# A change to a kernel

A Trainium2 kernel in Tile for eight cores. Each change is traced through the code before it is run; then its result is given, and at the end why.

## The inputs

From the reference program:

~~~python
kernel_name = 'mk_early_fusion_d1_tok_img512_r4_da2184'
~~~

The reference program's inputs, by name, type and shape, before any split over the cores:

~~~text
x: bfloat16 [16, 3, 224, 224]
txt: bfloat16 [16, 128, 128]
L0_tok_W: bfloat16 [128, 2352]
L0_tok_b: bfloat16 [128]
L0_tok_class_token: bfloat16 [1, 128]
L0_tok_pos_embed: bfloat16 [65, 128]
L0_attn_Wqk: bfloat16 [128, 256]
L0_attn_bqk: bfloat16 [256]
L0_attn_lepe_w: bfloat16 [128, 1, 3]
L0_attn_lepe_b: bfloat16 [128]
L0_ffn_gate_w: bfloat16 [8, 128]
L0_ffn_biases: bfloat16 [8]
L0_ffn_w1: bfloat16 [8, 128, 256]
L0_ffn_w3: bfloat16 [8, 128, 256]
L0_ffn_w2: bfloat16 [8, 256, 128]
L0_ffn_sw1: bfloat16 [128, 256]
L0_ffn_sw3: bfloat16 [128, 256]
L0_ffn_sw2: bfloat16 [256, 128]
~~~

## The kernel

This version passes the check below.

~~~python
import ml_dtypes
import numpy as np
from concourse import bass, mybir
from concourse.libnrt import PhysicalAddress, get_dma_mask_from_physical, physical_to_logical_core_id
BF = mybir.dt.bfloat16
F32 = mybir.dt.float32
ACT = mybir.ActivationFunctionType
ALU = mybir.AluOpType
ENG = mybir.EngineType
D = (0, 1, 0, 0, 2)
CH = ((0, 226), (226, 386))
TOK = (6, 7)
ORDER = (
    "G.8.1.0 G.5.0.1 G.0.1.2 G.6.1.3 TH..0. S.5.0. U.8.1.4 G.1.0.5 S.0.1. G.7.0.1 S.1.0. U.8.0.2 S.8.1. "
    "G.2.1.5 S.6.1. CT..0.0 H.8.1. S.7.0. L.0.0.3 CC..0. L.1.0.4 C.8.0. T.8.1. X.0.0. G.0.0.1 S.2.1. G.1.1.0 "
    "G.8.0.2 X.1.0. S.0.0. U.0.0.5 U.0.1.3 S.8.0. G.2.0.1 H.0.0. U.1.0.4 S.1.1. P.8.0. U.1.1.2 H.0.1. S.2.0. "
    "G.4.0.0 G.7.1.5 H.1.0. C.1.1. T.0.0. G.6.0.1 S.7.1. P.1.1. X.2.0. G.4.1.3 S.4.0. T.8.0. G.3.0.2 S.6.0. "
    "X.3.0. U.2.0.4 T.1.1. S.3.0. U.3.0.5 X.4.0. G.3.1.0 C.2.0. T.0.1. U.4.0.1 X.5.0. C.3.0. U.4.1.2 P.2.0. "
    "U.2.1.4 H.4.0. T.1.0. S.3.1. U.5.0.5 C.2.1. X.6.0. U.5.1.0 T.4.0. X.7.0. S.4.1. P.3.0. U.6.0.1 H.5.0. "
    "U.3.1.4 U.7.0.3 C.3.1. H.6.0. T.2.0. T.5.0. P.2.1. T.3.0. H.7.0. U.7.1.5 T.6.0. P.3.1. H.4.1. C.7.1. "
    "G.5.1.4 T.7.0. S.5.1. T.2.1. T.4.1. EA..0. P.7.1. U.6.1.1 T.3.1. H.5.1. TA..0.3 H.6.1. YA..0. T.5.1. "
    "T.7.1. EB..0. T.6.1. TB..0. YB..0."
)
N = 193
NP = 194
NT = 2 * N
def input_shard_spec():
    ax = ("core_a", "core_b", "hbm")
    return {"x": (ax, None, None, None), "txt": (ax, None, None)}
def _chip(arm):
    first = int(arm) % 128 // 8 * 8
    return range(first, first + 8)
def _root_of(arm):
    rank = arm.logical % 8
    zero = arm.logical - rank
    return rank, next(p for p in _chip(arm) if physical_to_logical_core_id(p, arm.node_id_4) == zero)
def _tables():
    inv = 1.0 / 10000.0 ** (np.arange(8) / 8.0)
    ang = np.outer(np.arange(N), inv)
    cos, sin = np.cos(ang), np.sin(ang)
    cp = np.arange(128)
    s, h, j = cp // 64, (cp // 8) % 8, cp % 8
    sgn = np.where(s == 0, -1.0, 1.0)[:, None]
    cosT, sinT = cos[:, j].T, sin[:, j].T * sgn
    mask = (h[:, None] == (cp // 16)[None, :]).astype(np.float64)
    jj = np.arange(64) % 8
    ctab = np.zeros((128, 6, 64))
    for z, rows in enumerate((slice(65, 193), slice(0, 65))):
        n = len(cos[rows])
        ctab[:n, 3 * z] = cos[rows][:, jj]
        ctab[:n, 3 * z + 1] = -sin[rows][:, jj]
        ctab[:n, 3 * z + 2] = sin[rows][:, jj]
    f = lambda cols: np.concatenate(cols, 1).astype(ml_dtypes.bfloat16)
    return f([ctab.reshape(128, 384)]), f([mask, cosT, sinT])
def kernel(tc, ins, outs):
    nc = tc.nc
    out = outs[0]
    groups = [list(range(8))]
    t1, t2 = _tables()
    t1_d = nc.inline_tensor(t1, name="t1")
    t2_d = nc.inline_tensor(t2, name="t2")
    with (
        tc.tile_pool(name="sb", bufs=1) as sp,
        tc.tile_pool(name="wk", bufs=3) as wp,
        tc.tile_pool(name="ps", bufs=6, space=bass.MemoryType.PSUM) as pp,
        tc.tile_pool(name="po", bufs=1, space=bass.MemoryType.PSUM) as po,
        tc.manual_schedule(engines={ENG.PE, ENG.Activation, ENG.DVE, ENG.Pool, ENG.SP}),
    ):
        def bank(shape, dt=F32, nm="bk"):
            return pp.tile(list(shape), dt, name=nm, tag="bk")
        def sb(shape, dt, nm):
            return sp.tile(list(shape), dt, name=nm)
        nc.scalar.preload_act_table_set("natural_log_exp_and_others")
        txt = sb([128, 256], BF, "txt")
        nc.sync.dma_start(out=txt[:], in_=ins["txt"].rearrange("b (p t) c -> (b p) (t c)", t=2))
        W = sb([128, 2352], BF, "W")
        nc.scalar.dma_start(out=W[:], in_=ins["L0_tok_W"][:, :])
        X = sb([84, 4160], BF, "X")
        Wqk = sb([128, 256], BF, "Wqk")
        def load_x(eng, b, c):
            eng.dma_start(
                out=X[c * 28:(c + 1) * 28, b * 2048:(b + 1) * 2048].rearrange("p (h w) -> p h w", w=256),
                in_=bass.AP(ins["x"], (b * 3 + c) * 50176 - 32 * b, [[224, 28], [6272, 8], [1, 256]]),
            )
        load_x(nc.sync, 0, 0)
        load_x(nc.scalar, 0, 1)
        load_x(nc.sync, 0, 2)
        nc.scalar.dma_start(out=Wqk[:], in_=ins["L0_attn_Wqk"][:, :])
        load_x(nc.sync, 1, 0)
        load_x(nc.sync, 1, 1)
        load_x(nc.sync, 1, 2)
        T1 = sb([128, 384], BF, "T1")
        nc.sync.dma_start(out=T1[:], in_=t1_d[:, :])
        T2 = sb([128, 514], BF, "T2")
        nc.sync.dma_start(out=T2[:], in_=t2_d[:, :])
        w1 = sb([128, 9, 256], BF, "w1")
        w3 = sb([128, 9, 256], BF, "w3")
        w2 = sb([128, 9, 2, 128], BF, "w2")
        nc.sync.dma_start(out=w1[:, 8], in_=ins["L0_ffn_sw1"][:, :])
        nc.sync.dma_start(out=w3[:, 8], in_=ins["L0_ffn_sw3"][:, :])
        nc.sync.dma_start(out=w2[:, 8], in_=ins["L0_ffn_sw2"].rearrange("(p t) d -> p t d", t=2))
        nc.sync.dma_start(out=w1[:, 0:8], in_=ins["L0_ffn_w1"][:].rearrange("e d h -> d e h"))
        nc.sync.dma_start(out=w3[:, 0:8], in_=ins["L0_ffn_w3"][:].rearrange("e d h -> d e h"))
        nc.sync.dma_start(out=w2[:, 0:8], in_=ins["L0_ffn_w2"][:].rearrange("e (p t) d -> p e t d", t=2))
        idf = sb([128, 128], F32, "idf")
        nc.gpsimd.memset(idf[:], 0.0)
        nc.gpsimd.affine_select(
            out=idf[:], in_=idf[:], pattern=[[-1, 128]], compare_op=ALU.not_equal, fill=1.0, base=0, channel_multiplier=1
        )
        onesm = sb([128, 128], BF, "onesm")
        nc.vector.memset(onesm[:], 1.0 / 128.0)
        zer = sb([128, 512], BF, "zer")
        nc.vector.memset(zer[:].bitcast(F32), 0.0)
        bqk = sb([2, 256], BF, "bqk")
        nc.vector.memset(bqk[:], 1.0)
        idb = sb([128, 128], BF, "idb")
        nc.vector.tensor_copy(idb[:], idf[:])
        cen = sb([128, 128], BF, "cen")
        nc.vector.tensor_tensor(cen[:], idb[:], onesm[:], ALU.subtract)
        swp = sb([128, 128], BF, "swp")
        nc.vector.tensor_copy(swp[:, 0:64], idb[:, 64:128])
        nc.vector.tensor_copy(swp[:, 64:128], idb[:, 0:64])
        ones = sb([128, 512], BF, "ones")
        nc.vector.memset(ones[:], 1.0)
        epsL = sb([128, 1], F32, "epsL")
        nc.vector.memset(epsL[:], 1e-5)
        epsD = sb([128, 1], F32, "epsD")
        nc.vector.memset(epsD[:], N * 1e-6)
        onef = sb([1, 1], F32, "onef")
        nc.vector.memset(onef[:], 1.0)
        neg1 = sb([128, 1], F32, "neg1")
        nc.vector.memset(neg1[:], -1.0)
        nc.gpsimd.dma_start(out=bqk[0:1], in_=ins["L0_attn_bqk"][:].unsqueeze(0))
        rows = sb([75, 128], BF, "rows")
        lbr = sb([1, 128], BF, "lbr")
        nc.gpsimd.dma_start(out=lbr[:], in_=ins["L0_attn_lepe_b"][:].unsqueeze(0))
        nc.gpsimd.dma_start(out=rows[65:66], in_=ins["L0_tok_b"][:].unsqueeze(0))
        nc.gpsimd.dma_start(out=rows[66:67], in_=ins["L0_tok_class_token"][:, :])
        nc.gpsimd.dma_start(out=rows[0:65], in_=ins["L0_tok_pos_embed"][:, :])
        nc.gpsimd.dma_start(out=rows[67:75], in_=ins["L0_ffn_gate_w"][:, :])
        lw = sb([128, 3], BF, "lw")
        nc.gpsimd.dma_start(out=lw[:], in_=ins["L0_attn_lepe_w"].rearrange("c o k -> c (o k)"))
        gb = sb([97, 8], BF, "gb")
        nc.gpsimd.dma_start(out=gb[:], in_=ins["L0_ffn_biases"][:].unsqueeze(0).broadcast_to([97, 8]))
        lwf = sb([128, 3], F32, "lwf")
        dg = sb([128, 3, 128], BF, "dg")
        mask, cosT, sinT = T2[:, 0:128], T2[:, 128:128 + N], T2[:, 321:321 + N]
        ctab = T1[:].rearrange("p (k f) -> p k f", k=6)
        A = lambda dt, nm: sb([128, 2, NP], dt, nm)
        hT, hTb, hc, sq, lnv, rstd = A(F32, "hT"), A(BF, "hTb"), A(F32, "hc"), A(BF, "sq"), A(F32, "lnv"), A(F32, "rstd")
        xlo, xn, xnb, qe, q, qc, qs = A(BF, "xlo"), A(F32, "xn"), A(BF, "xnb"), A(F32, "qe"), A(BF, "q"), A(BF, "qc"), A(BF, "qs")
        h2b, hc2, sq2 = A(BF, "h2b"), A(F32, "hc2"), A(BF, "sq2")
        ln2, rs2 = A(F32, "ln2"), A(F32, "rs2")
        lnd, rec, md0, att = sb([97, 4, 8], F32, "lnd"), sb([97, 4, 8], F32, "rec"), sb([128, 2, 8], BF, "md0"), sb([97, 2, 2, 128], BF, "att")
        for a in (q, qc, qs):
            nc.gpsimd.memset(a[:, :, N:NP], 1.0)
        x2, h2 = sb([128, 2, N], BF, "x2f"), sb([128, 2, N], F32, "h2f")
        recv = [sb([128, 8, 256], BF, f"recv{b}") for b in range(2)]
        yos = [po.tile([128, 512], F32, name=f"yo{b}") for b in range(2)]
        yof = yos[0][:]
        yts = [yos[i][:, 0:hi - lo] for i, (lo, hi) in enumerate(CH)]
        rows_ = [(hi - lo) // 2 for lo, hi in CH]
        yo1 = yos[0][:rows_[1], 0:256].rearrange("p (i d) -> p i d", i=2)
        kvp = yos[1][:, 0:256].rearrange("p (b d) -> p b d", b=2)
        Wq = sb([128, 128], BF, "Wq")
        bq = sb([2, 128], BF, "bq")
        Wk = Wqk[:, 128:256].rearrange("p (h s j) -> p s h j", s=2, j=8)
        bk = bqk[:, 128:256].rearrange("p (h s j) -> p s h j", s=2, j=8)
        def dummy(k, n=512):
            for _ in range(k):
                nc.tensor.matmul(yof[:, :n], lhsT=onesm[:], rhs=zer[:, :n], start=True, stop=True)
        def ln_a(lo, hi):
            n = hi - lo
            sl = slice(lo, hi)
            cm = bank([128, 2, 2, n], nm="cm")
            nc.tensor.matmul(cm[:, 0], lhsT=cen[:], rhs=hTb[:, :, sl], start=True, stop=True)
            nc.tensor.matmul(cm[:, 1], lhsT=onesm[:], rhs=hTb[:, :, sl], start=True, stop=True)
            nc.scalar.activation(sq[:, :, sl], cm[:, 0], ACT.Square)
            return cm[:, 1]
        def ln_b(lo, hi):
            sl = slice(lo, hi)
            vp = bank([128, 2, hi - lo], nm="vp")
            nc.tensor.matmul(vp[:], lhsT=onesm[:], rhs=sq[:, :, sl], start=True, stop=True)
            nc.scalar.activation(lnv[:, :, sl], vp[:], ACT.Ln, bias=epsL[:])
        def ln_c(lo, hi):
            sl = slice(lo, hi)
            nc.scalar.activation(rstd[:, :, sl], lnv[:, :, sl], ACT.Exp, scale=-0.5)
        def centre(lo, hi, src, mp):
            sl = slice(lo, hi)
            nc.vector.tensor_tensor(hc[:, :, sl], src[:, :, sl], mp, ALU.subtract)
        def biases(n):
            kp = bank([128, 2, 128], nm="kp")
            qp = bank([128, 2, n], nm="qp")
            for b in range(2):
                nc.tensor.matmul(kp[:n, b], lhsT=ones[0:2, :n], rhs=bk, start=b == 0, stop=False, skip_group_check=True)
            nc.tensor.matmul(qp[:], lhsT=bq[:], rhs=ones[0:2, 0:2 * n].rearrange("p (b n) -> p b n", b=2), start=True, stop=False, skip_group_check=True)
            return kp, qp
        def norm(lo, hi):
            sl = slice(lo, hi)
            nc.vector.tensor_tensor(xnb[:, :, sl], hc[:, :, sl], rstd[:, :, sl], ALU.mult)
            nc.gpsimd.tensor_tensor(xn[:, :, sl], hc[:, :, sl], rstd[:, :, sl], ALU.mult)
            nc.gpsimd.tensor_tensor(xlo[:, :, sl], xn[:, :, sl], xnb[:, :, sl], ALU.subtract)
        def attn_a(lo, hi, kp, qp):
            n = hi - lo
            sl = slice(lo, hi)
            for b in range(2):
                nc.tensor.matmul(kp[:n, b], lhsT=xnb[:, b, sl], rhs=Wk, start=False, stop=True, skip_group_check=True)
            nc.tensor.matmul(qp[:], lhsT=Wq[:], rhs=xnb[:, :, sl], start=False, stop=True, skip_group_check=True)
            vps = bank([128, 2, 128], BF, nm="vps")
            for b in range(2):
                nc.tensor.transpose(vps[:n, b], xnb[:, b, sl], idb[:])
            return vps
        def attn_b(lo, hi, kp, qp, vps, mid=lambda: None, late=lambda f: f()):
            n = hi - lo
            sl = slice(lo, hi)
            first = lo > 0
            ke = wp.tile([128, 2, 128], F32, name="ke")
            k = wp.tile([128, 2, 128], BF, name="k")
            v = wp.tile([128, 2, 128], BF, name="v")
            kc = wp.tile([128, 2, 128], BF, name="kc")
            ks = wp.tile([128, 2, 128], BF, name="ks")
            ti = 0 if first else 3
            nc.scalar.activation(ke[:n], kp[:n], ACT.Exp, bias=neg1[:n])
            mid()
            nc.scalar.activation(qe[:, :, sl], qp[:], ACT.Exp, bias=neg1[:])
            late(lambda: nc.scalar.copy(v[:n], vps[:n]))
            nc.vector.scalar_tensor_tensor(k[:n], ke[:n], 1.0, kp[:n], ALU.min, ALU.max)
            nc.gpsimd.tensor_tensor(
                ks[:n, :, 64:128], k[:n, :, 0:64], ctab[:n, ti + 2].unsqueeze(1).broadcast_to([n, 2, 64]), ALU.mult)
            return k, kc, ks, v
        def attn_b2(lo, hi, qp, k, kc, ks, v):
            n = hi - lo
            sl = slice(lo, hi)
            ti = 0 if lo > 0 else 3
            nc.vector.tensor_tensor(
                kc[:n].rearrange("p b (s f) -> p (b s) f", s=2), k[:n].rearrange("p b (s f) -> p (b s) f", s=2),
                ctab[:n, ti].unsqueeze(1).broadcast_to([n, 4, 64]), ALU.mult)
            nc.vector.tensor_tensor(
                ks[:n, :, 0:64], k[:n, :, 64:128], ctab[:n, ti + 1].unsqueeze(1).broadcast_to([n, 2, 64]), ALU.mult)
            if lo == 0:
                nc.vector.scalar_tensor_tensor(q[:, :, sl], qe[:, :, sl], 1.0, qp[:], ALU.min, ALU.max)
        def text_q(qp):
            nc.vector.scalar_tensor_tensor(q[:, :, 65:N], qe[:, :, 65:N], 1.0, qp[:], ALU.min, ALU.max)
        def attn_c(lo, hi, k, kc, ks, v):
            n = hi - lo
            sl = slice(lo, hi)
            first = lo > 0
            st = dict(skip_group_check=True)
            for b in range(2):
                nc.tensor.matmul(ksp[:, b:b + 1], lhsT=k[:n, b], rhs=ones[:n, 0:1], start=first and b == 0, stop=not first, **st)
            for b in range(2):
                nc.tensor.matmul(kvp[:, b], lhsT=kc[:n, b], rhs=v[:n, b], start=first and b == 0, stop=False, **st)
            for b in range(2):
                nc.tensor.matmul(kvp[:, b], lhsT=ks[:n, b], rhs=v[:n, b], start=False, stop=not first, **st)
        def rope_w(lo, hi):
            n = hi - lo
            sl = slice(lo, hi)
            qw = bank([128, 2, n], nm="qw")
            nc.tensor.matmul(qw[:], lhsT=swp[:], rhs=q[:, :, sl], start=True, stop=True)
            cT = cosT[:, sl].unsqueeze(1).broadcast_to([128, 2, n])
            sT = sinT[:, sl].unsqueeze(1).broadcast_to([128, 2, n])
            nc.gpsimd.tensor_tensor(qc[:, :, sl], q[:, :, sl], cT, ALU.mult)
            return qw, sT
        def rope_q(lo, hi, qw, sT):
            nc.vector.tensor_tensor(qs[:, :, lo:hi], qw[:], sT, ALU.mult)
        def tap(k, lo, hi):
            for part in (xnb, xlo):
                for b in B2:
                    nc.tensor.matmul(acc[b][:, lo:hi], lhsT=dg[:, k], rhs=part[:, b, lo + k - 1:hi + k - 1], start=False, stop=True, skip_group_check=True)
        Wf = W[:].bitcast(F32).rearrange("p (c j) -> p c j", j=14)
        Xv = X[:].rearrange("p (b r) -> p b r", b=2)[:, :, 0:2048].rearrange("p b (h w) -> p b h w", w=256)
        wts = []
        def w_turn(g):
            m = min(4, 14 - 4 * g)
            wps = bank([84, 4, 128], nm="wps")
            for t in range(m):
                nc.tensor.transpose(wps[:, t], Wf[:, :, 4 * g + t], idf[:])
            wt = sb([84, 4, 128], F32, f"wt{g}")
            wts.append((m, wt, wps))
        def w_evac(g, eng):
            m, wt, wps = wts[g]
            if eng == "v":
                nc.vector.tensor_copy(wt[:, :m], wps[:, :m])
            else:
                nc.scalar.copy(wt[:, :m], wps[:, :m])
        B2 = range(2)
        md = sb([128, 2, 128], BF, "md")
        maskb = mask.unsqueeze(1).broadcast_to([128, 2, 128])
        dummy(4)
        tp = bank([128, 2, 128], BF)
        for t in range(2):
            nc.tensor.transpose(tp[:, t], txt[:, 128 * t:128 * t + 128], idb[:])
        dummy(1)
        nc.vector.tensor_copy(hTb[:, :, 65:N].rearrange("c b (p t) -> c b p t", t=2), tp[:].rearrange("c t (b p) -> c b p t", b=2))
        perm = lambda o, i: nc.vector.tensor_copy(
            o.rearrange("p (s h j) -> p s h j", s=2, j=8), i.rearrange("p (h s j) -> p s h j", s=2, j=8))
        mp = ln_a(65, N)
        centre(65, N, hTb, mp)
        dummy(1)
        ln_b(65, N)
        perm(Wq[:], Wqk[:, 0:128])
        perm(bq[:], bqk[:, 0:128])
        for g in range(4):
            w_turn(g)
        w_evac(0, "s")
        ln_c(65, N)
        rp = bank([128, 75], BF, nm="rp")
        rT = sb([128, 75], F32, "rT")
        posT, bT, clsT, gT = rT[:, 0:65], rT[:, 65:66], rT[:, 66:67], rT[:, 67:75]
        pe = bank([128, 2, 8, 8], nm="pe")
        def patches(b, lo, hi):
            for j in range(lo, hi):
                wtb = wts[j // 8][1][:].bitcast(BF).rearrange("p a (h t) -> p a h t", t=2)
                rhs = Xv[:, b, :, j:j + 197:28]
                nc.tensor.matmul(pe[:, b], lhsT=wtb[:, j % 8 // 2, :, j % 2], rhs=rhs, start=j == 0 and b == 0, stop=j == 27, skip_group_check=True)
        w_evac(1, "v")
        w_evac(2, "s")
        patches(0, 0, 8)
        nc.tensor.transpose(rp[:], rows[:], idb[:75, :75])
        nc.scalar.copy(rT[:], rp[:])
        norm(65, N)
        w_evac(3, "v")
        nc.vector.tensor_copy(lwf[:], lw[:])
        for b in range(2):
            nc.gpsimd.tensor_tensor(hTb[:, b, 0:1], clsT, posT[:, 0:1], ALU.mult)
            nc.gpsimd.tensor_tensor(hT[:, b, 0:1], clsT, posT[:, 0:1], ALU.mult)
        for k in range(3):
            nc.vector.tensor_scalar(dg[:, k], idb[:], lwf[:, k:k + 1], None, ALU.mult)
        patches(1, 0, 8)
        for lo, hi in ((8, 16), (16, 28)):
            for b in range(2):
                patches(b, lo, hi)
        kp, qp = biases(128)
        vps = attn_a(65, N, kp, qp)
        pos = posT[:, 1:65].unsqueeze(1).broadcast_to([128, 2, 64])
        pev = pe[:].rearrange("p b h w -> p b (h w)")
        nc.vector.scalar_tensor_tensor(hTb[:, :, 1:65], pev, bT, pos, ALU.add, ALU.mult)
        nc.vector.scalar_tensor_tensor(hT[:, :, 1:65], pev, bT, pos, ALU.add, ALU.mult)
        hlo = sb([128, 2, 65], BF, "hlo")
        nc.gpsimd.tensor_tensor(hlo[:], hT[:, :, 0:65], hTb[:, :, 0:65], ALU.subtract)
        def turn():
            mp = ln_a(0, 65)
            centre(0, 65, hT, mp)
        after = []
        kk = attn_b(65, N, kp, qp, vps, turn, after.append)
        acc = [bank([128, N], nm=f"acc{b}") for b in B2]
        for b in B2:
            nc.tensor.matmul(acc[b][:, 65:N], lhsT=idb[:], rhs=hTb[:, b, 65:N], start=True, stop=True, skip_group_check=True)
        tap(0, 66, N)
        ln_b(0, 65)
        ln_c(0, 65)
        after[0]()
        tap(1, 65, N)
        qp_text = qp
        kp, qp = biases(65)
        ksp = bank([128, 2], nm="ksp")
        attn_b2(65, N, qp_text, *kk)
        norm(0, 65)
        text_q(qp_text)
        vps = attn_a(0, 65, kp, qp)
        attn_c(65, N, *kk)
        qwt, sTt = rope_w(65, N)
        tap(2, 65, N - 1)
        for b in B2:
            for part in (hTb[:, b, 0:65], hlo[:, b]):
                nc.tensor.matmul(acc[b][:, 0:65], lhsT=idb[:], rhs=part, start=False, stop=True, skip_group_check=True)
        for b in B2:
            nc.tensor.matmul(acc[b][:], lhsT=lbr[:], rhs=ones[0:1, 0:N], start=False, stop=True, skip_group_check=True)
        tap(1, 0, 65)
        tap(0, 1, 66)
        tap(2, 0, 65)
        kk = attn_b(0, 65, kp, qp, vps)
        attn_b2(0, 65, qp, *kk)
        attn_c(0, 65, *kk)
        qw, sT = rope_w(0, 65)
        dp = bank([97, 4, 8], nm="dp")
        nc.vector.tensor_tensor(md0[:], mask[:, ::16].unsqueeze(1).broadcast_to([128, 2, 8]), ksp[:].unsqueeze(2).broadcast_to([128, 2, 8]), ALU.mult)
        half = lambda u: slice(97 * u, 97 * u + 97)
        for i in range(4):
            nc.tensor.matmul(dp[:, i], lhsT=q[:, i // 2, half(i % 2)], rhs=md0[:, i // 2], start=i == 0, stop=True, skip_group_check=True)
        nc.scalar.activation(lnd[:], dp[:], ACT.Ln, bias=epsD[:97])
        nc.scalar.activation(rec[:], lnd[:], ACT.Exp, scale=-1.0)
        rope_q(65, N, qwt, sTt)
        nc.vector.tensor_tensor(md[:], kvp, maskb, ALU.mult)
        rope_q(0, 65, qw, sT)
        nm = [bank([97, 2, 128], nm=f"nm{b}") for b in B2]
        for u in (1, 0):
            for b in B2:
                nc.tensor.matmul(nm[b][:, u], lhsT=qc[:, b, half(u)], rhs=md[:, b], start=u == 1, stop=False, skip_group_check=True)
                nc.tensor.matmul(nm[b][:, u], lhsT=qs[:, b, half(u)], rhs=md[:, b], start=False, stop=True, skip_group_check=True)
        dummy(2)
        nc.gpsimd.memset(h2b[:, :, N:NP], 0.0)
        xf = A(F32, "xf")
        nc.gpsimd.memset(xf[:, :, N:NP], 0.0)
        for b in B2:
            nc.gpsimd.memset(recv[b][:].bitcast(F32), 0.0)
        cm2, vp2 = [], []
        for b in B2:
            nc.vector.tensor_tensor(
                att[:, b].rearrange("p u (h e) -> p (u h) e", h=8), nm[b][:].rearrange("p u (h e) -> p (u h) e", h=8),
                rec[:, 2 * b:2 * b + 2].rearrange("p u h -> p (u h)").unsqueeze(2).broadcast_to([97, 16, 16]), ALU.mult)
        for b in B2:
            for u in B2:
                m = 97 - u
                nc.tensor.matmul(acc[b][:, 97 * u:97 * u + m], lhsT=att[:m, b, u], rhs=idb[:m, :m], start=False, stop=True, skip_group_check=True)
            nc.scalar.copy(h2b[:, b, 0:N], acc[b][:])
            cm2.append(bank([128, 256], nm=f"cm2{b}"))
            nc.tensor.matmul(cm2[b][:, :NP], lhsT=cen[:], rhs=h2b[:, b], start=True, stop=True)
            nc.scalar.activation(sq2[:, b], cm2[b][:, :NP], ACT.Square)
        mean2 = bank([128, 2, 256], nm="mean2")
        nc.tensor.matmul(mean2[:, :, :NP], lhsT=onesm[:], rhs=h2b[:], start=True, stop=True)
        vp2 = [bank([128, 256], nm=f"vp2{b}") for b in B2]
        for b in B2:
            nc.vector.tensor_copy(h2[:, b], acc[b][:])
        for b in B2:
            nc.tensor.matmul(vp2[b][:, :NP], lhsT=onesm[:], rhs=sq2[:, b], start=True, stop=True)
            nc.vector.tensor_tensor(hc2[:, b, 0:N], h2[:, b], mean2[:, b, :N], ALU.subtract)
        for b in B2:
            nc.scalar.activation(ln2[:, b], vp2[b][:, :NP], ACT.Ln, bias=epsL[:])
        for b in B2:
            nc.scalar.activation(rs2[:, b], ln2[:, b], ACT.Exp, scale=-0.5)
        dummy(D[4])
        for b in B2:
            nc.vector.tensor_tensor(xf[:, b, 0:N], hc2[:, b, 0:N], rs2[:, b, 0:N], ALU.mult)
        nc.gpsimd.tensor_tensor(x2[:, 0], hc2[:, 0, 0:N], rs2[:, 0, 0:N], ALU.mult)
        nc.vector.tensor_tensor(x2[:, 1], hc2[:, 1, 0:N], rs2[:, 1, 0:N], ALU.mult)
        nc.scalar.preload_act_table_set("silu_and_others")
        sm = lambda shape, nm: sb(shape, F32, nm)
        y = sb([128, 2, 256], BF, "y")
        x2f = x2[:].rearrange("p b n -> p (b n)")
        h2f = h2[:].rearrange("p b n -> p (b n)")
        sb_, mx, mb = (sm([97, 4, 8], nm) for nm in ("sb_", "mx", "mb"))
        g1, g2, th, u_ = sm([97, 4, 8], "g1"), sm([97, 4, 8], "g2"), sm([97, 4, 2], "th"), sm([97, 4, 2], "u_")
        du, su, ru = (sm([97, 4], nm) for nm in ("du", "su", "ru"))
        comb = sb([97, 4, 8], BF, "comb")
        scls = [bank([97, 2, 8], nm="scl") for _ in B2]
        def logits(b, u):
            nc.tensor.matmul(scls[b][:, u], lhsT=xf[:, b, 97 * u:97 * u + 97], rhs=gT, start=u == 0, stop=True, skip_group_check=True)
        def ranks(b):
            for u in B2:
                nc.vector.max(mx[:, 2 * b + u], scls[b][:, u])
            nc.vector.tensor_tensor(sb_[:, 2 * b:2 * b + 2], scls[b][:], gb[:].unsqueeze(1).broadcast_to([97, 2, 8]), ALU.add)
            for u in B2:
                nc.vector.max(mb[:, 2 * b + u], sb_[:, 2 * b + u])
        def weigh():
            b8 = lambda a: a.broadcast_to([97, 4, 8])
            nc.gpsimd.tensor_tensor(du[:], th[:, :, 0], th[:, :, 1], ALU.subtract)
            nc.vector.tensor_tensor(g1[:], sb_[:], b8(mb[:, :, 0:1]), ALU.is_ge)
            nc.gpsimd.tensor_tensor(g1[:], g1[:], b8(du[:].unsqueeze(2)), ALU.mult)
            nc.vector.tensor_scalar(u_[:], th[:], 1.0, 1e-30, ALU.add, ALU.max)
            nc.vector.tensor_tensor(g2[:], sb_[:], b8(mb[:, :, 1:2]), ALU.is_ge)
            nc.vector.tensor_tensor(su[:], u_[:, :, 0], u_[:, :, 1], ALU.add)
            nc.vector.tensor_tensor(g2[:], g2[:], b8(u_[:, :, 1:2]), ALU.mult)
            nc.vector.reciprocal(ru[:], su[:])
            nc.vector.tensor_tensor(g1[:], g1[:], g2[:], ALU.add)
            nc.vector.tensor_tensor(comb[:], g1[:], b8(ru[:].unsqueeze(2)), ALU.mult)
        xes = sb([128, 8, NT], BF, "xes")
        cT_ = sb([8, NT], BF, "cT_")
        cbc = sb([128, 8, NT], BF, "cbc")
        ysb = [sb([128, hi - lo], BF, f"ysb{c}") for c, (lo, hi) in enumerate(CH)]
        banks = [bank([128, 512], nm="mb") for _ in range(6)]
        at, sl, hid, done, toks = {}, {}, {}, [0, 0], 0
        im = lambda a: a.rearrange("p (b u) n -> p b (u n)", b=2)[:, :, 0:N]
        pair = lambda ap, c: ap[:, 0:2 * (CH[c][1] - CH[c][0])].rearrange("p (t n) -> p t n", t=2)
        four = lambda ap: ap[:, 0:388].rearrange("p (i n) -> p i n", i=4)
        def moe(op, e, c, k):
            nonlocal toks
            lo, hi = CH[c]
            if k is not None:
                at[op, e, c] = banks[k]
            if op in "GU":
                w, rhs = (w1, x2f[:, lo:hi]) if op == "G" else (w3, x2f[:, lo:hi] if e == 8 else xes[:, e, lo:hi])
                for t in range(2):
                    nc.tensor.matmul(pair(at[op, e, c], c)[:, t], lhsT=w[:, e, t::2], rhs=rhs, start=t == 0, stop=t == 1, skip_group_check=True)
            elif op == "S":
                sl[e, c] = sb([128, 2, hi - lo], BF, f"sl{e}_{c}")
                nc.scalar.activation(sl[e, c][:], pair(at["G", e, c], c), ACT.Silu)
            elif op == "H":
                hid[e, c] = wp.tile([128, 2, 256], BF, name="hid", bufs=8)[:, :, :hi - lo]
                nc.vector.tensor_tensor(hid[e, c], pair(at["U", e, c], c), sl[e, c][:], ALU.mult)
            elif op == "C":
                hid[e, c] = wp.tile([128, 2, 256], BF, name="bs", bufs=8)[:, :, :hi - lo]
                nc.scalar.copy(hid[e, c], pair(at["U", e, c], c))
            elif op == "P":
                nc.gpsimd.tensor_tensor(hid[e, c], hid[e, c], sl[e, c][:], ALU.mult)
            elif op == "T":
                tok = c == 1 and e in TOK
                if not tok:
                    done[c] += 1
                for t in range(2):
                    if not tok:
                        nc.tensor.matmul(yts[c], lhsT=w2[:, e, t], rhs=hid[e, c][:, t], start=done[c] == 1 and t == 0, stop=t == 1, skip_group_check=True)
                        continue
                    for i in range(2):
                        nc.tensor.matmul(yo1[:, i], lhsT=hid[e, c][:, t, i::2], rhs=w2[:, e, t], start=toks == 0, stop=t == 1, skip_group_check=True)
                        toks += 1
            elif op == "L":
                for i in range(4):
                    nc.tensor.matmul(four(at[op, e, c])[:, i], lhsT=comb[:, i, e:e + 1].broadcast_to([97, 128]), rhs=idb[:97, :97], start=i == 0, stop=True, skip_group_check=True)
            elif op == "X" and e < 2:
                nc.vector.tensor_tensor(xes[:, e].rearrange("p (b n) -> p b n", b=2), x2[:], im(four(at["L", e, c])), ALU.mult)
            elif op == "X":
                nc.vector.tensor_tensor(xes[:, e], x2f, cbc[:, e], ALU.mult)
            elif op == "TH":
                nc.scalar.activation(th[:], mx[:, :, 0:2], ACT.Tanh, scale=0.5)
                weigh()
            elif op == "CT":
                for i in range(4):
                    nc.tensor.matmul(four(at[op, e, c])[:8, i], lhsT=comb[:, i], rhs=idb[:97, :97], start=i == 0, stop=True, skip_group_check=True)
            elif op == "CC":
                nc.vector.tensor_copy(cT_[:].rearrange("p (b n) -> p b n", b=2), im(four(at["CT", e, c])[:8]))
                for x in range(2, 8):
                    nc.sync.dma_start(out=cbc[:, x], in_=cT_[x:x + 1].unsqueeze(1).broadcast_to([1, 128, NT]))
            elif op in ("EA", "EB"):
                c = "AB".index(op[1])
                nc.vector.tensor_tensor(ysb[c][:], yts[c], h2f[:, slice(*CH[c])], ALU.add)
            elif op == "TA":
                for i in range(2):
                    nc.tensor.matmul(at[op, e, c][:rows_[0], 128 * i:128 * i + 128], lhsT=ysb[0][:, i::2], rhs=idb[:], start=i == 0, stop=True, skip_group_check=True)
            elif op == "YA":
                nc.scalar.copy(y[:rows_[0], 0], at["TA", e, c][:rows_[0], 0:256])
                send(0)
            elif op == "TB":
                for i in range(2):
                    nc.tensor.matmul(yo1[:, i], lhsT=ysb[1][:, i::2], rhs=idb[:], start=toks == 0, stop=True, skip_group_check=True)
                    toks += 1
            elif op == "YB":
                nc.vector.tensor_copy(y[:rows_[1], 1, 0:128], yo1[:, 0])
                nc.scalar.copy(y[:rows_[1], 1, 128:256], yo1[:, 1])
                send(1)
            else:
                assert False, op
        with tc.collective(replica_groups=groups, shared_outs=[recv[0][:], recv[1][:]], sems=2) as cc:
            def send(b):
                for arm in tc.SwitchCoreId([ENG.Pool]):
                    rank, root = _root_of(arm)
                    if rank == 0:
                        tot = sum(bin(get_dma_mask_from_physical(p_, root)).count("1") for p_ in _chip(arm) if p_ != root)
                        if b == 0:
                            cc.wait_entry_barrier(synchronizes=[])
                        cc.wait_inc(cc.sems[b], tot, acquire=[recv[b][:]])
                    else:
                        pa = PhysicalAddress.from_phys(root, node_id=arm.node_id_4)
                        cc.remote_dma(
                            recv[b][:rows_[b], rank], y[:rows_[b], b], remote_sem=cc.sems[b], pid=pa.pnc, routing_id=pa.rid,
                            dma_engine_mask=get_dma_mask_from_physical(int(arm) % 128, root),
                        )
            steps = [step.split(".") for step in ORDER.split()]
            for b, u in ((0, 0), (0, 1), (1, 0)):
                logits(b, u)
            ranks(0)
            for i, (op, e, c, k) in enumerate(steps):
                if i == 1:
                    logits(1, 1)
                    ranks(1)
                moe(op, int(e) if e else 0, int(c), int(k) if k else None)
        o = out[:].rearrange("(r b) n d -> r (b n) d", b=2)
        for arm in tc.SwitchCoreId([ENG.SP]):
            if arm.logical % 8 == 0:
                for b in B2:
                    tok2 = o[:, slice(*CH[b])].rearrange("r (p t) d -> p r (t d)", t=2)
                    nc.sync.dma_start(out=tok2[:, 0], in_=y[:rows_[b], b])
                    nc.sync.dma_start(out=tok2[:, 1:8], in_=recv[b][:rows_[b], 1:8])
~~~

## The check

Each version is built for the chip and then run in the instruction-level simulator with its race detector on. The run must end, and the outputs must be finite and agree with the reference within bounds. A version can fail by a data race, a semaphore race, a deadlock, NaN or inf, wrong values, a read of memory that it has not written, or a refusal by the build. The simulator fills memory that was never written with NaN and refuses most reads of bytes that still belong to an earlier tile. Tile gives a tile its slot at its first write; tiles of one tag take their slots in the order in which the code first writes them, while other ready work may be reordered; a deadlock over slots is found when the kernel is built.

## Change 1, to the kernel above

~~~diff
--- before.py
+++ after.py
@@ -189,28 +189,27 @@
             sl = slice(lo, hi)
             nc.vector.tensor_tensor(hc[:, :, sl], src[:, :, sl], mp, ALU.subtract)
         def biases(n):
-            kp = bank([128, 2, 128], nm="kp")
-            qp = bank([128, 2, n], nm="qp")
-            for b in range(2):
-                nc.tensor.matmul(kp[:n, b], lhsT=ones[0:2, :n], rhs=bk, start=b == 0, stop=False, skip_group_check=True)
-            nc.tensor.matmul(qp[:], lhsT=bq[:], rhs=ones[0:2, 0:2 * n].rearrange("p (b n) -> p b n", b=2), start=True, stop=False, skip_group_check=True)
-            return kp, qp
+            kq = bank([128, 4, 128], nm="kq")
+            nc.tensor.matmul(kq[:, 2:4, 0:n], lhsT=bq[:], rhs=ones[0:2, 0:2 * n].rearrange("p (b n) -> p b n", b=2), start=True, stop=False, skip_group_check=True)
+            for b in range(2):
+                nc.tensor.matmul(kq[:n, b], lhsT=ones[0:2, :n], rhs=bk, start=False, stop=False, skip_group_check=True)
+            return kq
         def norm(lo, hi):
             sl = slice(lo, hi)
             nc.vector.tensor_tensor(xnb[:, :, sl], hc[:, :, sl], rstd[:, :, sl], ALU.mult)
             nc.gpsimd.tensor_tensor(xn[:, :, sl], hc[:, :, sl], rstd[:, :, sl], ALU.mult)
             nc.gpsimd.tensor_tensor(xlo[:, :, sl], xn[:, :, sl], xnb[:, :, sl], ALU.subtract)
-        def attn_a(lo, hi, kp, qp):
+        def attn_a(lo, hi, kq):
             n = hi - lo
             sl = slice(lo, hi)
             for b in range(2):
-                nc.tensor.matmul(kp[:n, b], lhsT=xnb[:, b, sl], rhs=Wk, start=False, stop=True, skip_group_check=True)
-            nc.tensor.matmul(qp[:], lhsT=Wq[:], rhs=xnb[:, :, sl], start=False, stop=True, skip_group_check=True)
+                nc.tensor.matmul(kq[:n, b], lhsT=xnb[:, b, sl], rhs=Wk, start=False, stop=True, skip_group_check=True)
+            nc.tensor.matmul(kq[:, 2:4, 0:n], lhsT=Wq[:], rhs=xnb[:, :, sl], start=False, stop=True, skip_group_check=True)
             vps = bank([128, 2, 128], BF, nm="vps")
             for b in range(2):
                 nc.tensor.transpose(vps[:n, b], xnb[:, b, sl], idb[:])
             return vps
-        def attn_b(lo, hi, kp, qp, vps, mid=lambda: None, late=lambda f: f()):
+        def attn_b(lo, hi, kq, vps, mid=lambda: None, late=lambda f: f()):
             n = hi - lo
             sl = slice(lo, hi)
             first = lo > 0
@@ -220,11 +219,11 @@
             kc = wp.tile([128, 2, 128], BF, name="kc")
             ks = wp.tile([128, 2, 128], BF, name="ks")
             ti = 0 if first else 3
-            nc.scalar.activation(ke[:n], kp[:n], ACT.Exp, bias=neg1[:n])
+            nc.scalar.activation(ke[:n], kq[:n, 0:2], ACT.Exp, bias=neg1[:n])
             mid()
-            nc.scalar.activation(qe[:, :, sl], qp[:], ACT.Exp, bias=neg1[:])
+            nc.scalar.activation(qe[:, :, sl], kq[:, 2:4, 0:n], ACT.Exp, bias=neg1[:])
             late(lambda: nc.scalar.copy(v[:n], vps[:n]))
-            nc.vector.scalar_tensor_tensor(k[:n], ke[:n], 1.0, kp[:n], ALU.min, ALU.max)
+            nc.vector.scalar_tensor_tensor(k[:n], ke[:n], 1.0, kq[:n, 0:2], ALU.min, ALU.max)
             nc.gpsimd.tensor_tensor(
                 ks[:n, :, 64:128], k[:n, :, 0:64], ctab[:n, ti + 2].unsqueeze(1).broadcast_to([n, 2, 64]), ALU.mult)
             return k, kc, ks, v
@@ -238,9 +237,9 @@
             nc.vector.tensor_tensor(
                 ks[:n, :, 0:64], k[:n, :, 64:128], ctab[:n, ti + 1].unsqueeze(1).broadcast_to([n, 2, 64]), ALU.mult)
             if lo == 0:
-                nc.vector.scalar_tensor_tensor(q[:, :, sl], qe[:, :, sl], 1.0, qp[:], ALU.min, ALU.max)
+                nc.vector.scalar_tensor_tensor(q[:, :, sl], qe[:, :, sl], 1.0, qp[:, 2:4, 0:n], ALU.min, ALU.max)
         def text_q(qp):
-            nc.vector.scalar_tensor_tensor(q[:, :, 65:N], qe[:, :, 65:N], 1.0, qp[:], ALU.min, ALU.max)
+            nc.vector.scalar_tensor_tensor(q[:, :, 65:N], qe[:, :, 65:N], 1.0, qp[:, 2:4, 0:128], ALU.min, ALU.max)
         def attn_c(lo, hi, k, kc, ks, v):
             n = hi - lo
             sl = slice(lo, hi)
@@ -330,8 +329,8 @@
         for lo, hi in ((8, 16), (16, 28)):
             for b in range(2):
                 patches(b, lo, hi)
-        kp, qp = biases(128)
-        vps = attn_a(65, N, kp, qp)
+        kq = biases(128)
+        vps = attn_a(65, N, kq)
         pos = posT[:, 1:65].unsqueeze(1).broadcast_to([128, 2, 64])
         pev = pe[:].rearrange("p b h w -> p b (h w)")
         nc.vector.scalar_tensor_tensor(hTb[:, :, 1:65], pev, bT, pos, ALU.add, ALU.mult)
@@ -342,7 +341,7 @@
             mp = ln_a(0, 65)
             centre(0, 65, hT, mp)
         after = []
-        kk = attn_b(65, N, kp, qp, vps, turn, after.append)
+        kk = attn_b(65, N, kq, vps, turn, after.append)
         acc = [bank([128, N], nm=f"acc{b}") for b in B2]
         for b in B2:
             nc.tensor.matmul(acc[b][:, 65:N], lhsT=idb[:], rhs=hTb[:, b, 65:N], start=True, stop=True, skip_group_check=True)
@@ -350,14 +349,16 @@
         ln_b(0, 65)
         ln_c(0, 65)
         after[0]()
+        dummy(1)
         tap(1, 65, N)
-        qp_text = qp
-        kp, qp = biases(65)
+        dummy(1, 256)
+        qp_text = kq
+        kq = biases(65)
         ksp = bank([128, 2], nm="ksp")
         attn_b2(65, N, qp_text, *kk)
         norm(0, 65)
         text_q(qp_text)
-        vps = attn_a(0, 65, kp, qp)
+        vps = attn_a(0, 65, kq)
         attn_c(65, N, *kk)
         qwt, sTt = rope_w(65, N)
         tap(2, 65, N - 1)
@@ -369,8 +370,8 @@
         tap(1, 0, 65)
         tap(0, 1, 66)
         tap(2, 0, 65)
-        kk = attn_b(0, 65, kp, qp, vps)
-        attn_b2(0, 65, qp, *kk)
+        kk = attn_b(0, 65, kq, vps)
+        attn_b2(0, 65, kq, *kk)
         attn_c(0, 65, *kk)
         qw, sT = rope_w(0, 65)
         dp = bank([97, 4, 8], nm="dp")
~~~

### Trace

1. The hunks, in order.
 - `biases`: two `bk` tiles become one `kq = bank([128, 4, 128])`. The q bias goes first with `start=True` into `kq[:, 2:4, 0:n]`, then two k biases with `start=False` into `kq[:n, b]`.
 - `attn_a`: three accumulating matmuls retarget to `kq`.
 - `attn_b`: two Exp reads and one Vector read move to `kq`.
 - `attn_b2`, `text_q`: read `qp[:, 2:4, ...]`.
 - Callers: pass `kq`. `dummy(1)` goes before `tap(1, 65, N)` and `dummy(1, 256)` after it, and `qp_text = kq`.
 - The last calls pass `kq`.

2. Size. 4 × 128 × 4 bytes = 2048 bytes per partition, exactly one PSUM bank, and PSUM tiles are padded to a bank. Columns 0..255 hold k for b = 0, 1. The q half starts at columns 256 and 384. For n = 128, q fills 256..511; for n = 65 it fills 256..320 and 384..448. The output stays inside one bank, with 256 or 130 columns per matmul.

3. Do the k biases overwrite stale data, now that neither has `start=True`? The q matmul has `lhsT=bq[:]`, which is [2, 128], so M = 128 and four quadrants are written. The Trainium skill's PSUM page says the first-matmul flag clears the bits over the whole 2 KiB bank on the quadrants written. All 512 columns are clear, then q's own columns are set. The k matmul at b = 0 finds columns 0..127 clear and overwrites; b = 1 does so at 128..255. MATMULs run in program order per the same page, so q's clear precedes them. Columns are disjoint, which that page requires of groups sharing a bank and quadrant.

4. Does anything clear the bits between bias and product? After `biases(128)` comes `attn_a(65, N, kq)` with `start=False` on all three. The k products add at 0..255, the q product at 256..511. After `biases(65)` the PE runs the following: `attn_a`'s own matmuls, once `xnb` is normalised. The `ksp` tile is only allocated there and is written later in its own bank. For n = 65 k covers partitions 0..64, and the set bits on 65..95 of the third quadrant concern columns 0..255 only, where q never writes. The sums are bias plus product, as meant.

5. Operands. The q bias rhs is `ones[0:2, 0:2*n]` viewed [2, 2, n], matching output [128, 2, n]. `bk` gives 128 columns to `kq[:n, b]`. `ke[:n]` is [n, 2, 128], as is `kq[:n, 0:2]`. `qe[:, :, sl]` matches `kq[:, 2:4, 0:n]`. The Vector op has one PSUM input beside `ke` in SBUF. In `attn_b2` only `lo == 0` reads q, so n = 65; `text_q` reads 0:128 of a tile written with n = 128. Every read column and partition was written.

6. Could ScalarE and VectorE now meet in one bank? The Exp into `qe` reads columns 256 and up while the Vector `scalar_tensor_tensor` into `k` reads 0..255. Formerly these were two banks; even read against read would be a collision on the chip. Tile's bank tracker orders two engines' accesses to one bank of one tensor, and both halves are one tile, so the Vector read waits for the `qe` Exp. The PE's q product likewise precedes the `ke` Exp.

7. Does that new wait make a cycle? ScalarE's order is `ke` Exp, the Square inside `turn`, then `qe` Exp. The Square needs `cm` from the PE, which needs `hTb[:, :, 0:65]`, written by VectorE before `turn`, and by GpSimd for column 0. VectorE runs `centre` from `turn`, then the `k` op. Neither `qe` nor Square needs the `k` op, so every edge points backwards in program order. In the second call `mid` is empty and the order is simpler.

8. Slots of tag `bk`, six. Does the merge extend a lifetime? `kq` lives from the first bias until its last reader, `text_q` or `attn_b2(0, ...)`, which is the old `qp`'s span; the shorter `kp` disappears.
 - First part: `pe`, `kq`, `vps`, `cm`, `acc0`, `acc1` is six at most, with `pe` read out before `turn` and `cm` finished by `centre`; `vp` follows.
 - Middle: `acc0`, `acc1`, text `kq`, new `kq`, `ksp`, second `vps` is six. The next tile, `qw` for text, needs the text `kq` released; its last reader `text_q` is earlier in the code, and the `qw` matmul reads `q` from it anyway. `ksp` is first written in `attn_c(65, ...)`, after that `vps`.
 - End: second `kq` and `vps` end before `rope_w(0, 65)`.
 No step holds more than before, so the demand fits.

9. The text v copy. `after[0]()` still precedes `attn_c(65, N, ...)`, and its `vps` tile is released there. Unchanged.

10. The dummies. They write `yof`, which is `yos[0]`, with `start=True`. Is live data there? `kvp` is in `yos[1]`; `yts[0]` and `yo1` are first written in the `T` steps, and `dummy(2)` already runs later. `acc` lies in other banks, so no partial sum loses its bits. `onesm` and `zer` were written at the start; `zer[:, :256]` is in range. Both neighbours on the PE are taps into `acc`, another bank.

11. Names. All uses of `kp` and the old `qp` are replaced: `attn_b2(65, N, qp_text, *kk)` ignores the tile's q half, and `text_q(qp_text)` takes the text `kq` before release, because `kq = biases(65)` rebinds only after `qp_text = kq`.

12. Weighing. The riskiest access is the k accumulation without its own start flag, closed by the q matmul's `start=True` over all 128 partitions, issued first on the PE. Second is the shared-bank read by ScalarE and VectorE, ordered because `kq` is a single tile. No fault is left, so the forecast is a pass.

Verdict before the run: it passes the check (chance of passing: 93 in 100).

### Result

The version passed the check.

## Why change 1 passed

A near version read memory that it had not written, or went out of bounds:

~~~text
concourse.bass_interp.WorkerFailure: Worker process crashed during simulation: 1 (exit code 1), 2 (exit code 1), 3 (exit code 1), 4 (exit code 1), 5 (exit code 1), 6 (exit code 1), 7 (exit code 1), 8 (exit code 1)
Worker 1 raised RuntimeError: Attempt to read data for psum tensor kq_377 (id: 18) accessed memory that's potentially conflicting with
- cm_350 (line 70, id: 14)
(The other workers' errors are in this exception's `raised`, and on stderr.)
~~~

From that version to this one:

~~~diff
--- before.py
+++ after.py
@@ -191,7 +191,7 @@
         def biases(n):
             kq = bank([128, 4, 128], nm="kq")
-            for b in range(2):
-                nc.tensor.matmul(kq[:n, b], lhsT=ones[0:2, :n], rhs=bk, start=b == 0, stop=False, skip_group_check=True)
-            nc.tensor.matmul(kq[:, 2:4, 0:n], lhsT=bq[:], rhs=ones[0:2, 0:2 * n].rearrange("p (b n) -> p b n", b=2), start=False, stop=False, skip_group_check=True)
+            nc.tensor.matmul(kq[:, 2:4, 0:n], lhsT=bq[:], rhs=ones[0:2, 0:2 * n].rearrange("p (b n) -> p b n", b=2), start=True, stop=False, skip_group_check=True)
+            for b in range(2):
+                nc.tensor.matmul(kq[:n, b], lhsT=ones[0:2, :n], rhs=bk, start=False, stop=False, skip_group_check=True)
             return kq
         def norm(lo, hi):
~~~

The riskiest place is `biases(65)`, where k and q share one bank and only one start flag remains. In this version the first matmul there is the q bias, with `lhsT=bq[:]` of shape [2, 128]. It writes 128 partitions, so its `start=True` clears all four quadrants of the 2 KiB bank. The two k biases then overwrite clear columns 0..255, and the later products add to the biases.

The near version gave the flag to the k bias, `kq[:n, b]`. With n = 65 that writes partitions 0..64, so by the PSUM page it clears three quadrants, 0..95. The q bias with `start=False` then reached partitions 96..127 uncleared. Bits that the slot's earlier tile had set there would make it add to old data. The message names that: `kq_377` meets bytes of `cm_350`. `kq_377` is likely the tile of `biases(65)`, since n = 128 clears every quadrant. Whichever `ln_a` call made `cm_350`, its second start matmul leaves bits set on columns (130..259 or 256..511) that q's columns 256..320 overlap.

The rule comes from the skill page; the message agrees. The earlier kernel was protected by a separate `qp` tile with its own `start=True`.

The trace in hindsight. The forecast was right. Step 3 decided it: M = 128 clears four quadrants before the k biases. It showed why the order works, though not that the opposite order breaks only at n = 65. Step 4 carried the check on to the products and to partitions 65..95. The bank arithmetic, 2048 bytes, and the six-slot count recount correctly. One sentence of step 10 is false: the dummies' neighbours on the PE are not all taps. The first dummy follows the `vp` matmul of `ln_b(0, 65)`, and the second precedes the q bias of `biases(65)` into `kq`; only `tap(1, 65, N)` between them writes `acc`. Those tiles are in other banks than `yos[0]` too, so the conclusion of that step stands. The check settles the doubts on slots and on the wait in step 7; the bank sharing of ScalarE and VectorE in step 6 rests on Tile's ordering, and its behaviour on a chip is not run.

To carry over. When two accumulations are merged into one PSUM bank with a single start flag, check that the flagged matmul comes first and writes every quadrant that the others write, at the smallest partition count of any call.
